# A change to a kernel

A Trainium2 kernel in raw Bass. Each change is traced through the code before it is run; then its result is given, and at the end why.

## The inputs

The reference program's inputs, by name, type and shape:

~~~text
x: float32 [16, 112, 256]
ctx_1024: float32 [16, 375, 256]
mask_1x1xSxS2_if1: int32 [1, 1, 112, 375]
mask_BxS2_bf1: bool [16, 375]
L0_attn_Wqkv: float32 [256, 768]
L0_attn_bqkv: float32 [768]
L0_attn_Wproj: float32 [256, 256]
L0_attn_bproj: float32 [256]
L0_attn_gamma: float32 []
L0_xattn_W_q: float32 [256, 256]
L0_xattn_W_k: float32 [256, 256]
L0_xattn_W_v: float32 [256, 256]
L0_xattn_W_o: float32 [256, 256]
L0_ffn_gate_w: float32 [256, 8]
L0_ffn_gate_b: float32 [8]
L0_ffn_w1: float32 [8, 256, 1024]
L0_ffn_b1: float32 [8, 1024]
L0_ffn_w2: float32 [8, 1024, 256]
L0_ffn_b2: float32 [8, 256]
L0_ffn_ws1: float32 [256, 1024]
L0_ffn_bs1: float32 [1024]
L0_ffn_ws2: float32 [1024, 256]
L0_ffn_bs2: float32 [256]
L1_attn_Wq: float32 [256, 256]
L1_attn_bq: float32 [256]
L1_attn_Wk: float32 [256, 256]
L1_attn_bk: float32 [256]
L1_attn_Wv: float32 [256, 256]
L1_attn_bv: float32 [256]
L1_attn_Wo: float32 [256, 256]
L1_attn_bo: float32 [256]
L1_attn_J_attn: float32 [16, 16, 16]
L1_attn_lambda_attn: float32 []
L1_xattn_W_q: float32 [256, 256]
L1_xattn_b_q: float32 [256]
L1_xattn_W_kv: float32 [256, 512]
L1_xattn_b_kv: float32 [512]
L1_xattn_W_o: float32 [256, 256]
L1_xattn_b_o: float32 [256]
L1_ffn_q_w: float32 [1024, 256]
L1_ffn_k_w: float32 [1024, 256]
L1_ffn_v_w: float32 [64, 256, 128]
L1_ffn_o_w: float32 [64, 128, 256]
L1_ffn_sel_v_w: float32 [64, 256]
L1_ffn_sel_o_w: float32 [64, 256]
L1_ffn_route_scale: float32 [1]
~~~

## The kernel

This version passes the check below. Parts that the changes do not touch are left out, as marked.

~~~python
from contextlib import ExitStack
import concourse.bass as bass
from concourse import mybir
F32 = mybir.dt.float32
F32R = mybir.dt.float32r
U8 = mybir.dt.uint8
I32 = mybir.dt.int32
ALU = mybir.AluOpType
ACT = mybir.ActivationFunctionType
AX = mybir.AxisListType
B, T, D = 16, 112, 256
TOK = B * T
P = 128
DC = D // P
S2 = 375
KT, KP = 3, 125
CB = 4
NC = B // CB
CT = CB * T
# ... lines 20 to 22 left out
ds = bass.ds
# ... lines 24 to 45 left out
class Chain:
    def __init__(self, engine, sem, base=0):
        self.engine, self.sem, self.base, self.n = engine, sem, base, 0
    def link(self, instruction, passed=None):
        self.n += 1
        instruction.then_inc(self.sem, 1)
        if passed is None:
            self.engine.wait_ge(self.sem, self.base + self.n)
        else:
            wait_apart(self.engine, passed, (self.sem, self.base + self.n))
def wait(engine, sem, count):
    if not isinstance(count, int) or count > 0:
        engine.wait_ge(sem, count)
def wait_apart(engine, passed, *waits):
    for sem, count in waits:
        wait(engine, sem, count)
    if not all(isinstance(count, int) for sem, count in waits):
        engine.sem_inc(passed, 1)
def split_product(nc, out, w, x, first=True, last=True):
    nc.tensor.matmul(out, w[0], x[0], start=first, stop=False)
# ... lines 66 to 71 left out
def stage_load(nc, x_in, x, xt, ident):
    with Stage(nc, "load") as s:
        ps = s.banks("ps", 4)
        loaded, ident_zero, ident_ready = s.sem("loaded"), s.sem("ident_zero"), s.sem("ident_ready")
        transposed, xt_ready = s.sem("transposed"), s.sem("xt_ready")
# ... lines 77 to 87 left out
        def _(pe):
            pe.wait_ge(loaded, 16)
            pe.wait_ge(ident_ready, 1)
            for c in range(NC):
                for d in range(DC):
                    n = c * DC + d
                    if n >= 4:
                        pe.wait_ge(xt_ready, n - 3)
# ... lines 96 to 100 left out
        def _(act):
            for n in range(NC * DC):
                c, d = n // DC, n % DC
                act.wait_ge(transposed, n + 1)
                nc.scalar.copy(xt[:, d, c * CT:(c + 1) * CT], ps[:, n % 4, 0:CT]).then_inc(xt_ready, 1)
def stage_decay_attention(nc, x, xt, ident, Wqkv, bqkv, Wproj, bproj, gamma):
    with Stage(nc, "decay") as s:
# ... lines 108 to 116 left out
        xs = s.sb("xs", [P, DC, CT])
        qk = s.sb("qk", [P, 4, CT])
# ... lines 119 to 126 left out
        o = s.sb("o", [P, DC, CT])
# ... lines 128 to 131 left out
        rstd = s.sb("rstd", [T, CB])
        xn = s.sb("xn", [T, CB, D])
        ps = s.banks("ps", 8)
        w_loaded, act_passed, dve_passed = s.sem("w_loaded"), s.sem("act_passed"), s.sem("dve_passed")
        gam_loaded, mask_ready, pool_chain = s.sem("gam_loaded"), s.sem("mask_ready"), s.sem("pool_chain")
        half_ready = s.sem("half_ready")
        xs_ready, qk_done, v_done, qk_ready = (s.sem(n) for n in ("xs_ready", "qk_done", "v_done", "qk_ready"))
        chain = s.sem("chain")
        s_done, shifted, exped, normed = s.sem("s_done"), s.sem("shifted"), s.sem("exped"), s.sem("normed")
        t_done, pt_ready, o_done, o_ready = (s.sem(n) for n in ("t_done", "pt_ready", "o_done", "o_ready"))
        y_done, var_ready, rstd_ready, xn_ready = (s.sem(n) for n in ("y_done", "var_ready", "rstd_ready", "xn_ready"))
# ... lines 143 to 148 stand in the diff
            sp.dma_start(wp[:], Wproj.rearrange("(c p) n -> p c n", p=P)).then_inc(w_loaded, 16)
            for m in range(4):
                sp.dma_start(qk_bias[:, m:m + 1], column(bqkv, m)).then_inc(w_loaded, 16)
            sp.dma_start(v_bias[:], rows(bqkv[2 * D:3 * D], T)).then_inc(w_loaded, 16)
            sp.dma_start(y_bias[:], rows(bproj, T)).then_inc(w_loaded, 16)
            sp.dma_start(gam[:], rows(gamma, T)).then_inc(gam_loaded, 16)
        @block.gpsimd
        def _(pool):
            c = Chain(pool, pool_chain)
            pool.memset(half[:], -0.5).then_inc(half_ready, 1)
            c.link(pool.iota(power[:], pattern=[[-1, T]], base=0, channel_multiplier=1,
                             allow_small_or_imprecise_dtypes=True))
            c.link(pool.tensor_scalar_max(power[:], power[:], 0.0))
            pool.wait_ge(gam_loaded, 16)
            c.link(pool.tensor_tensor(mask[:], gam[:].broadcast_to([T, T]), power[:], ALU.pow))
            pool.affine_select(out=mask[:], in_=mask[:], compare_op=ALU.is_ge, fill=0.0, base=0,
                               pattern=[[-1, T]], channel_multiplier=1).then_inc(mask_ready, 1)
            with pool.Fori(0, NC) as c:
                pool.wait_ge(var_ready, c + 1)
                pool.tensor_tensor(rstd[:], var[:], half[:], ALU.pow).then_inc(rstd_ready, 1)
                pool.wait_ge(xn_ready, c + 1)
                pool.tensor_copy(x[:, ds(c * CB, CB), :], xn[:]).then_inc(x_stored, 1)
# ... lines 171 to 199 stand in the diff
                        last = nc.tensor.matmul(ps[:, d, j * T:(j + 1) * T], v[:, j, d * P:(d + 1) * P],
                                                pt[:, j, :], start=True, stop=True)
                    last.then_inc(o_done, 1)
                pe.wait_ge(o_ready, DC * c + DC)
                for j in range(CB):
                    for k in range(DC):
                        last = nc.tensor.matmul(ps[0:T, 2 + j // 2, (j % 2) * D:(j % 2 + 1) * D],
# ... lines 207 to 247 stand in the diff
                ch.link(nc.vector.reduce_max(mx[:], sc[:], axis=AX.X))
                nc.vector.tensor_tensor(sc[:], sc[:], mx[:].unsqueeze(2).broadcast_to([T, CB, T]),
                                        ALU.subtract).then_inc(shifted, 1)
                dve.wait_ge(exped, c + 1)
                ch.link(nc.vector.reduce_sum(rs[:], e[:], axis=AX.X))
                ch.link(nc.vector.reciprocal(ri[:], rs[:]))
                nc.vector.tensor_tensor(pr[:], e[:], ri[:].unsqueeze(2).broadcast_to([T, CB, T]),
# ... lines 255 to 260 stand in the diff
                for j in range(CB):
                    last = nc.vector.bn_stats(st[:, j, :], y[:, j, :])
                ch.link(last, dve_passed)
                for j in range(CB):
                    last = nc.vector.bn_aggr(mv[:, j, :], st[:, j, :])
# ... lines 266 to 277 stand in the diff
        wraw = s.sb("wraw", [P, 4, DC, D])
        wt = [s.sb(f"w{n}", [P, DC, D]) for n in range(4)]
        w = [wt[n] if transposed[n] else wraw[:, n] for n in range(4)]
        qk_bias = s.sb("qk_bias", [P, 2, DC])
        v_bias = s.sb("v_bias", [P, D])
        o_bias = s.sb("o_bias", [T, D])
        half = s.sb("half", [T, 1])
        cx_raw = [s.sb(f"cx_raw{i}", [KP, KT, D]) for i in range(2)]
        cx = s.sb("cx", [P, DC, S2])
        PAIR = 2 * HD
        KEYS = S2 + S2 % 2
# ... lines 289 to 312 left out
        xn = s.sb("xn", [T, D])
        ps = s.banks("ps", 8)
# ... lines 315 to 324 left out
        s_done, s_max, exped, t_done = (s.sem(n) for n in ("s_done", "s_max", "exped", "t_done"))
# ... lines 326 to 328 left out
        xn_ready, xt_done, xt_ready, chain = (s.sem(n) for n in ("xn_ready", "xt_done", "xt_ready", "chain"))
        CHAIN = 5
# ... lines 331 to 334 left out
        def over_batches(engine, batch):
            batch(0, 0, True, False)
            with engine.Fori(0, (B - 2) // 2) as i:
# ... lines 338 to 340 left out
        def wait_front_read(engine, b, u):
            if u < 0:
                b, u = b - 1, u + UNITS
            if isinstance(b, int) and b < 0:
                return
            if u < 2:
                engine.wait_ge(f_act, b * ACT_UNITS + u + 1)
            else:
                engine.wait_ge(f_dve, b * DVE_UNITS + u - 1)
        def wait_turned_read(engine, b, h):
            if h < 0:
                b, h = b - 1, h + H
            if isinstance(b, int) and b < 0:
                return
            engine.wait_ge(pt_act if h % 2 == 1 else pt_dve, b * (H // 2) + h // 2 + 1)
        @block.sync
        def _(sp):
# ... lines 358 to 367 left out
            def load(b, parity):
                wait_apart(sp, sp_passed, (f_done, b * UNITS - 2 * UNITS + DC))
                sp.dma_start(cx_raw[parity][:], ctx[ds(b, 1)].rearrange("a (k p) d -> p (a k) d", p=KP))\
                  .then_inc(ctx_loaded[parity], 16)
                if mask_by_batch:
                    wait_apart(sp, sp_passed, (mask_ready, b - 1))
                    sp.dma_start(mask_raw[parity][:], mask[ds(b, 1)].broadcast_to([T, S2]))\
                      .then_inc(mask_loaded[parity], 16)
            def stack(b, parity):
# ... lines 377 to 385 left out
                wait_apart(sp, sp_passed, (s_done, (b - 1) * H))
                if isinstance(b, int) and b < 2:
# ... lines 388 to 403 left out
            with sp.Fori(0, (B - 4) // 2) as i:
# ... lines 405 to 413 left out
        def _(pool):
# ... lines 415 to 432 left out
            def batch(b, parity, first, last):
                if mask_by_batch and not last:
                    convert_mask(b + 1, 1 - parity)
                if not first:
                    normalise(b - 1)
            def normalise(b):
                pool.wait_ge(var_ready, b + 1)
                pool.tensor_tensor(rstd[:], var[:], half[:], ALU.pow).then_inc(rstd_ready, 1)
                pool.wait_ge(xn_ready, b + 1)
                pool.tensor_copy(x[:, ds(b, 1), :], xn[:].unsqueeze(1)).then_inc(x_stored, 1)
# ... lines 443 to 445 left out
        def _(pe):
# ... lines 447 to 455 left out
            def front(b, parity, u):
# ... lines 457 to 464 left out
                elif u in (2, 5):
# ... lines 466 to 472 left out
                    if u == 2:
                        for m in range(DC):
                            for k in range(DC):
                                last = nc.tensor.matmul(bank[:, D + m * T:D + (m + 1) * T],
                                                        w[QW][:, k, m * P:(m + 1) * P], xt[:, k, ds(b * T, T)],
# ... lines 478 to 483 left out
            def scores(b, parity, h):
# ... lines 485 to 489 left out
                nc.tensor.matmul(ps[0:T, SCORES + h % 2, 0:KEYS], q[parity][:, h // 2, h % 2, :],
                                 kk[parity][:, h // 2, :], start=True, stop=True).then_inc(s_done, 1)
# ... lines 492 to 498 left out
            def values(b, parity, h):
                wait_turned_read(pe, b, h)
                if h == 0:
                    wait(pe, o_read, b)
                r = h % 4 * 32
                for t in range(KT):
                    last = nc.tensor.matmul(ps[r:r + 32, OUT, h // 4 * T:(h // 4 + 1) * T], vv[parity][:, t, h, :],
                                            pt[:, h % NB, t * T:(t + 1) * T], start=t == 0, stop=t == KT - 1)
                last.then_inc(pv_done, 1)
            def tail(b, part):
# ... lines 509 to 525 left out
                else:
                    pe.wait_ge(xn_ready, b + 1)
                    for k in range(DC):
                        last = nc.tensor.transpose(ps[:, TAIL, k * T:(k + 1) * T], xn[:, k * P:(k + 1) * P], ident[0:T, 0:T])
                    last.then_inc(xt_done, 1)
            TAIL_AT = {6: 0, 8: 1, 10: 2, 14: 3}
            FRONT_AT = {0: 0, 1: 1, 4: 2, 5: 3, 7: 4, 10: 5}
            def batch(b, parity, first, last):
                for i in range(H):
# ... lines 535 to 537 left out
                    elif not first:
# ... lines 539 to 541 left out
                    if not first and i in TAIL_AT:
                        tail(b - 1, TAIL_AT[i])
                    if i >= VL:
                        values(b, parity, i - VL)
                    elif not first:
                        values(b - 1, 1 - parity, i - VL + H)
# ... lines 548 to 552 left out
            for h in range(H - VL, H):
                values(B - 1, 1, h)
# ... lines 555 to 557 left out
        def _(act):
            turned = [n for n in range(4) if transposed[n]]
            for i, n in enumerate(turned):
                act.wait_ge(w_turned, i + 1)
                nc.scalar.copy(w[n][:].rearrange("p a b -> p (a b)"), ps[:, n, :]).then_inc(w_ready, 1)
# ... lines 563 to 565 left out
            def front(b, parity, u):
                act.wait_ge(f_done, b * UNITS + u + 1)
                bank = ps[:, FRONT + u % 2, :]
                if u < 2:
                    nc.scalar.copy(cx[:, u, :], bank[:, 0:S2]).then_inc(f_act, 1)
# ... lines 571 to 585 left out
            def evacuate(b, h):
                act.wait_ge(t_done, b * H + h + 1)
                wait(act, pv_done, b * H + h - NB + 1)
                nc.scalar.copy(pt[:, h % NB, :], ps[0:KP, TURNED + h % 2, 0:KT * T]).then_inc(pt_act, 1)
            def tail(b, part):
                if part == 0:
                    act.wait_ge(pv_done, b * H + H)
                    wait(act, t1_done, b)
                    nc.scalar.copy(osb[:], ps[:, OUT, 0:4 * T]).then_inc(o_read, 1)
                elif part == 1:
                    act.wait_ge(t2_done, b + 1)
                    nc.scalar.copy(o[:].rearrange("p a b -> p (a b)"), ps[:, TAIL, 0:DC * T]).then_inc(o_ready, 1)
                else:
                    act.wait_ge(xt_done, b + 1)
                    nc.scalar.copy(xt[:, :, ds(b * T, T)], ps[:, TAIL, 0:DC * T].rearrange("p (a b) -> p a b", a=DC))\
                        .then_inc(xt_ready, 1)
            TAIL_AT = {5: 0, 9: 1, 15: 2}
            FRONT_AT = {0: 0, 1: 1, 4: 2, 5: 3, 7: 4}
            def batch(b, parity, first, last):
                for i in range(H):
                    if not first and TAIL_AT.get(i) == 0:
                        tail(b - 1, 0)
                    if (i - EL) % 2 == 1:
                        if i >= EL:
                            evacuate(b, i - EL)
                        elif not first:
# ... lines 612 to 615 left out
                    if not first and TAIL_AT.get(i, 0) > 0:
# ... lines 617 to 626 left out
        def _(dve):
            pre = Chain(dve, chain)
# ... lines 629 to 661 left out
            def maximum(b, parity, h):
                wait_apart(dve, dve_passed, (s_done, b * H + h + 1), (exped, b * H + h - NB + 1))
# ... lines 664 to 671 left out
            def tail(b, parity, part, ch):
# ... lines 673 to 678 left out
                elif part == 1:
                    ch.link(nc.vector.tensor_add(y[:].unsqueeze(1), x[:, ds(b, 1), :], o_bias[:].unsqueeze(1)))
# ... lines 681 to 685 left out
                else:
                    dve.wait_ge(rstd_ready, b + 1)
                    wait(dve, x_stored, b)
                    nc.vector.tensor_scalar(xn[:], y[:], mv[:, 0:1], rstd[:], ALU.subtract, ALU.mult).then_inc(xn_ready, 1)
            TAIL_AT = {7: 0, 11: 1, 13: 2}
            FRONT_AT = {5: 2, 6: 3, 8: 4, 10: 5}
            def batch(b, parity, first, last):
                ch = Chain(dve, chain, before if first else before + (b - 1) * CHAIN)
                for i in range(H):
# ... lines 695 to 699 left out
                    if not first and i in TAIL_AT:
                        tail(b - 1, 1 - parity, TAIL_AT[i], ch)
                    if (i - EL) % 2 == 0:
                        if i >= EL:
                            evacuate(b, i - EL)
                        elif not first:
                            evacuate(b - 1, i - EL + H)
                assert ch.n == (0 if first else CHAIN), ch.n
# ... lines 708 to 713 left out
            ch = Chain(dve, chain, before + (B - 1) * CHAIN)
            for part in range(3):
                tail(B - 1, 1, part, ch)
def stage_coupled_attention(nc, x, xt, ident, weights, biases, J, lam):
    with Stage(nc, "coupled") as s:
        QW, KW, VW, OW = range(4)
        GH = 4
        G = H // GH
# ... lines 722 to 731 left out
        xs = s.sb("xs", [P, DC, T])
# ... lines 733 to 754 left out
        xn = s.sb("xn", [T, D])
        ps = s.banks("ps", 8)
# ... lines 757 to 760 left out
        xs_ready, qk_done, v_done, j_done = (s.sem(n) for n in ("xs_ready", "qk_done", "v_done", "j_done"))
        qk_ready, tanh_ready, v_ready, qj_ready, k_ready = (s.sem(n) for n in ("qk_ready", "tanh_ready", "v_ready", "qj_ready", "k_ready"))
        s_done, shifted, exped, summed, t_done, pt_ready, pv_done = (
            s.sem(n) for n in ("s_done", "shifted", "exped", "summed", "t_done", "pt_ready", "pv_done"))
        o_read, t1_done, otok_ready, t2_done = (s.sem(n) for n in ("o_read", "t1_done", "otok_ready", "t2_done"))
        o_ready, y_done, var_ready, rstd_ready = (s.sem(n) for n in ("o_ready", "y_done", "var_ready", "rstd_ready"))
        xn_ready, xt_done, xt_ready, chain = (s.sem(n) for n in ("xn_ready", "xt_done", "xt_ready", "chain"))
        CHAIN = G + 5
        LOADS = 2 * DC + 3
        block = s.block()
        def over_batches(engine, batch):
            batch(0, 0, 0, False)
            batch(1, 1, 1, False)
            with engine.Fori(0, (B - 4) // 2) as i:
# ... lines 775 to 793 left out
        def _(pool):
            c = Chain(pool, pool_chain)
# ... lines 796 to 805 left out
            def normalise(b):
                pool.wait_ge(var_ready, b + 1)
                pool.tensor_tensor(rstd[:], var[:], half[:], ALU.pow).then_inc(rstd_ready, 1)
                pool.wait_ge(xn_ready, b + 1)
                pool.tensor_copy(x[:, ds(b, 1), :], xn[:].unsqueeze(1)).then_inc(x_stored, 1)
# ... lines 811 to 816 left out
        def _(pe):
# ... lines 818 to 825 left out
            def front(b, parity, u, which=(0, 1)):
                bank = ps[:, FRONT + u % 2, :]
                if u == 0:
                    pe.wait_ge(xs_ready, b + 1)
                    wait(pe, qj_ready, b)
                    for n in which:
                        for m in range(DC):
                            for k in range(DC):
                                last = nc.tensor.matmul(bank[:, (n * DC + m) * T:(n * DC + m + 1) * T],
                                                        w[(QW, KW)[n]][:, k, m * P:(m + 1) * P], xs[:, k, :],
# ... lines 836 to 838 left out
                elif u == 1:
                    wait(pe, v_ready, b)
                    for k in range(DC):
                        last = nc.tensor.matmul(bank[0:T, 0:D], xs[:, k, :], w[VW][:, k, :],
                                                start=k == 0, stop=k == DC - 1)
                    last.then_inc(v_done, 1)
                else:
                    pe.wait_ge(tanh_ready, 2 * b + 1)
                    if isinstance(b, int) and b == 0:
# ... lines 848 to 851 left out
            def scores(b, parity, g):
# ... lines 853 to 861 left out
                nc.tensor.matmul(bank, qj[parity][:, c, :], knm[parity][:, c, h:h + GH, :].rearrange("p a b -> p (a b)"),
                                 start=False, stop=True).then_inc(s_done, 1)
# ... lines 864 to 869 left out
            def values(b, parity, g):
                pe.wait_ge(pt_ready, b * G + g + 1)
                if g == 0:
                    wait(pe, o_read, b)
                    pe.wait_ge(v_ready, b + 1)
                for j in range(GH):
                    last = nc.tensor.matmul(ps[j * 32:j * 32 + 32, OUT, g * T:(g + 1) * T], vv[parity][:, g * GH + j, :],
                                            pt[:, g % NB, j, :], start=True, stop=True)
                last.then_inc(pv_done, 1)
            def tail(b, part):
# ... lines 880 to 896 left out
                else:
                    pe.wait_ge(xn_ready, b + 1)
                    for k in range(DC):
                        last = nc.tensor.transpose(ps[:, TAIL, k * T:(k + 1) * T], xn[:, k * P:(k + 1) * P], ident[0:T, 0:T])
                    last.then_inc(xt_done, 1)
            for u in range(3):
                front(0, 0, u)
            def steps(b, parity, before, last):
                for g in range(G):
# ... lines 906 to 910 left out
                    if g == 0:
                        if before == 2:
                            tail(b - 2, 3)
                        if before:
                            values(b - 1, 1 - parity, G - 2)
                        if not last:
                            front(b + 1, 1 - parity, 0, (0,))
                        if before:
                            values(b - 1, 1 - parity, G - 1)
                        if not last:
                            front(b + 1, 1 - parity, 0, (1,))
                    else:
                        if not last and g < 3:
                            front(b + 1, 1 - parity, g)
                        if g >= 2:
                            values(b, parity, g - 2)
# ... lines 927 to 931 left out
            values(B - 1, 1, G - 2)
            values(B - 1, 1, G - 1)
# ... lines 934 to 936 left out
        def _(act):
            for n in range(4):
                act.wait_ge(w_turned, n + 1)
                nc.scalar.copy(w[n][:].rearrange("p a b -> p (a b)"), ps[:, n, :]).then_inc(w_ready, 1)
            act.wait_ge(const_ready, 2)
            def front(b, parity, u):
                bank = ps[:, FRONT + u % 2, :]
                if u == 0:
                    wait(act, v_done, b)
                    nc.scalar.copy(xs[:], xt[:, :, ds(b * T, T)]).then_inc(xs_ready, 1)
                elif u == 1:
# ... lines 948 to 956 left out
                    last.then_inc(qk_ready, 1)
                    act.wait_ge(qk_ready, b + 1)
                    nc.scalar.activation(qn[:], q[parity][:], ACT.Tanh).then_inc(tanh_ready, 1)
                elif u in (2, 3):
                    wait(act, s_done, (b - 1) * G)
# ... lines 962 to 975 left out
            def evacuate(b, g):
                act.wait_ge(t_done, b * G + g + 1)
                wait(act, pv_done, b * G + g - NB + 1)
                nc.scalar.copy(pt[:, g % NB].rearrange("p a b -> p (a b)"), ps[0:T, TURNED + g % 2, 0:GH * T])\
                    .then_inc(pt_ready, 1)
            def tail(b, part):
                if part == 0:
                    act.wait_ge(pv_done, b * G + G)
                    wait(act, t1_done, b)
                    nc.scalar.copy(osb[:], ps[:, OUT, 0:4 * T]).then_inc(o_read, 1)
                elif part == 1:
                    act.wait_ge(t2_done, b + 1)
                    nc.scalar.copy(o[:].rearrange("p a b -> p (a b)"), ps[:, TAIL, 0:DC * T]).then_inc(o_ready, 1)
                else:
                    act.wait_ge(xt_done, b + 1)
                    nc.scalar.copy(xt[:, :, ds(b * T, T)], ps[:, TAIL, 0:DC * T].rearrange("p (a b) -> p a b", a=DC))\
                        .then_inc(xt_ready, 1)
# ... lines 993 to 1018 left out
        def _(dve):
# ... lines 1020 to 1023 left out
            def front(b, parity, u):
                if u == 0:
                    dve.wait_ge(v_done, b + 1)
                    nc.vector.tensor_add(vv[parity][:, :, 0:HD], ps[0:T, FRONT + 1, 0:D].rearrange("p (h d) -> p h d", d=HD),
                                         v_bias[:].rearrange("p (h d) -> p h d", d=HD)).then_inc(v_ready, 1)
                else:
                    dve.wait_ge(qk_ready, b + 1)
# ... lines 1031 to 1033 left out
            def shift(b, g, ch):
                dve.wait_ge(s_done, b * G + g + 1)
# ... lines 1036 to 1043 left out
            def tail(b, parity, part, ch):
# ... lines 1045 to 1050 left out
                elif part == 1:
                    ch.link(nc.vector.tensor_add(y[:].unsqueeze(1), x[:, ds(b, 1), :], o_bias[:].unsqueeze(1)))
# ... lines 1053 to 1057 left out
                else:
                    dve.wait_ge(rstd_ready, b + 1)
                    wait(dve, x_stored, b)
                    nc.vector.tensor_scalar(xn[:], y[:], mv[:, 0:1], rstd[:], ALU.subtract, ALU.mult).then_inc(xn_ready, 1)
            def batch(b, parity, before, last):
                ch = Chain(dve, chain, b * CHAIN - 5 if before else 0)
# ... lines 1064 to 1081 left out
            ch = Chain(dve, chain, B * CHAIN - 5)
# ... lines 1083 to 1085 left out
def split_tokens(nc, s, act, dve, xt, xh, xl, high_ready, low_ready):
    for c in range(NC):
        cols = slice(c * CT, (c + 1) * CT)
        if act is not None:
            nc.scalar.copy(xh[:, :, cols], xt[:, :, cols]).then_inc(high_ready, 1)
        if dve is not None:
            dve.wait_ge(high_ready, c + 1)
            nc.vector.tensor_sub(xl[:, :, cols], xt[:, :, cols], xh[:, :, cols].bitcast(F32)).then_inc(low_ready, 1)
def top_two(nc, chain, ramp, values, best, second, sel1, sel2, work, groups, E):
    def wide(v):
        return v[:].unsqueeze(2).broadcast_to([T, groups, E])
    for n, (top, sel) in enumerate(((best, sel1), (second, sel2))):
        chain.link(nc.vector.reduce_max(top[:], values[:], axis=AX.X))
        yield
        chain.link(nc.vector.tensor_tensor(sel[:], values[:], wide(top), ALU.is_equal))
# ... lines 1101 to 1107 left out
        if n == 0:
            chain.link(nc.vector.scalar_tensor_tensor(out=values[:], in0=sel[:], scalar=-3e38, in1=values[:],
                                                      op0=ALU.mult, op1=ALU.add))
            yield
def stage_moe_routes(nc, x, xt, ident, gate_w, gate_b, b2, bs2, comb_t, acc, E):
    with Stage(nc, "routes") as s:
# ... lines 1114 to 1121 left out
        ps = s.banks("ps", 8)
# ... lines 1123 to 1138 left out
        def _(pe):
            pe.wait_ge(loaded, 64)
            for b in range(B):
                for k in range(DC):
                    last = nc.tensor.matmul(ps[0:T, 0, b * E:(b + 1) * E], xt[:, k, b * T:(b + 1) * T], gw[:, k, :],
# ... lines 1144 to 1150 left out
            for c in range(NC):
                pe.wait_ge(comb_t_ready, c + 1)
                for m in range(DC):
# ... lines 1154 to 1156 left out
                    nc.tensor.matmul(ps[:, 5 + n % 2, 0:CT], b2_all[:, m * P:(m + 1) * P], comb_t[:, c * CT:(c + 1) * CT],
                                     start=True, stop=True).then_inc(bias_done, 1)
        @block.scalar
        def _(act):
            act.wait_ge(gap_ready, 1)
            nc.scalar.activation(share[:], work[:], ACT.Exp).then_inc(exped, 1)
            for c in range(NC):
                act.wait_ge(turned, c + 1)
                nc.scalar.copy(comb_t[:, c * CT:(c + 1) * CT], ps[0:E + 1, 1 + c, 0:CT]).then_inc(comb_t_ready, 1)
        @block.vector
        def _(dve):
            c = Chain(dve, chain_sem)
# ... lines 1169 to 1183 left out
            for n in range(NC * DC):
                dve.wait_ge(bias_done, n + 1)
                cols = slice(n // DC * CT, (n // DC + 1) * CT)
                nc.vector.tensor_add(acc[:, n % DC, cols], ps[:, 5 + n % 2, 0:CT], xt[:, n % DC, cols]).then_inc(acc_ready, 1)
def stage_moe(nc, x, xt, ident, w1, b1, w2, ws1, bs1, ws2, comb_t, acc, E, HID):
    HT = HID // P
    with Stage(nc, "moe") as s:
# ... lines 1191 to 1200 left out
        gate = s.sb("gate", [P, 2, CT])
        h32 = s.sb("h32", [P, 2, CT])
        hh, hl = (s.sb(n, [P, HT, CT], F32R) for n in ("hh", "hl"))
        part = s.sb("part", [P, DC, CT])
        ps = s.banks("ps", 8)
# ... lines 1206 to 1208 left out
        x_high, x_low, up_done, gelu_done, chain, h_ready, down_done = (
            s.sem(n) for n in ("x_high", "x_low", "up_done", "gelu_done", "chain", "h_ready", "down_done"))
# ... lines 1211 to 1219 left out
        def over_experts(engine, turn):
            turn(0, 0, True, False)
            with engine.Fori(0, (E - 2) // 2) as i:
# ... lines 1223 to 1227 left out
        def _(sp):
# ... lines 1229 to 1232 left out
            with sp.Fori(0, E) as e:
                sp.wait_ge(w_low, e * PIECES + PIECES)
                sp.dma_start(w1_raw[:].unsqueeze(1), w1[ds(e, 1)].rearrange("a (c p) n -> p a c n", p=P)).then_inc(w_loaded, 16)
                sp.dma_start(w2_raw[:].unsqueeze(1), w2[ds(e, 1)].rearrange("a (m p) n -> p a m n", p=P)).then_inc(w_loaded, 16)
# ... lines 1237 to 1240 left out
        def _(pe):
# ... lines 1242 to 1246 left out
            def up(t, parity, c, j):
                wait(pe, gelu_done, (t * NC + c) * HT + j - 1)
                for k in range(DC):
                    last = split_product(nc, ps[:, UP + j % 2, 0:CT], [w[:, k, j * P:(j + 1) * P] for w in w1s[parity]],
                                         [a[:, k, c * CT:(c + 1) * CT] for a in (xh, xl)], k == 0, k == DC - 1)
                last.then_inc(up_done, 1)
            def down(t, parity, c, j):
# ... lines 1254 to 1257 left out
                for m in range(DC):
                    last = split_product(nc, ps[:, DOWN + 2 * (c % 2) + m, 0:CT],
# ... lines 1260 to 1262 left out
            def turn(t, parity, first, last):
                pe.wait_ge(w_low, t * PIECES + PIECES)
                for c in range(NC):
                    pe.wait_ge(cm_ready, t + 1)
                    wait(pe, gate_ready, t * NC + c)
                    nc.tensor.matmul(ps[:, GATE, 0:CT], ones[:], cm[:, c * CT:(c + 1) * CT], start=True, stop=True)\
                        .then_inc(gate_done, 1)
                    for j in range(HT):
# ... lines 1271 to 1273 left out
                        elif not first:
# ... lines 1275 to 1281 left out
        def _(act):
            act.wait_ge(w_loaded, 32)
            split_tokens(nc, s, act, None, xt, xh, xl, x_high, x_low)
            for raw, high, low in pieces(0):
                nc.scalar.copy(high, raw).then_inc(w_high, 1)
            act.wait_ge(b_turned, 1)
            nc.scalar.copy(b1_all[:], ps[:, GATE, 0:(E + 1) * HT]).then_inc(b_ready, 1)
            act.wait_ge(b_ready, 1)
            def turn(t, parity, first, last):
                wait(act, gelu_done, t * NC * HT - NC * HT + 1)
                e = E if first else t - 1
                nc.scalar.copy(b1c[parity][:], b1_all[:, ds(e * HT, HT)]).then_inc(bc_ready, 1)
                act.wait_ge(bc_ready, t + 1)
                for c in range(NC):
                    for j in range(HT):
# ... lines 1297 to 1299 left out
                        nc.scalar.activation(h32[:, j % 2, :], ps[:, UP + j % 2, 0:CT], ACT.Gelu,
                                             bias=b1c[parity][:, j:j + 1]).then_inc(gelu_done, 1)
                        if j == 3:
                            act.wait_ge(gate_done, t * NC + c + 1)
                            wait(act, added, t * NC + c - 1)
                            nc.scalar.copy(gate[:, c % 2, :], ps[:, GATE, 0:CT]).then_inc(gate_ready, 1)
                        piece = next_piece(c, j)
                        if not last and piece is not None:
# ... lines 1308 to 1311 left out
                            nc.scalar.copy(high, raw).then_inc(w_high, 1)
            over_experts(act, turn)
        @block.vector
        def _(dve):
            nc.vector.tensor_scalar(cm[:], comb_t[:], ident[0:E + 1, E:E + 1], None, ALU.mult).then_inc(cm_ready, 1)
            split_tokens(nc, s, None, dve, xt, xh, xl, x_high, x_low)
# ... lines 1318 to 1320 left out
            def add(t, c, ch):
# ... lines 1322 to 1325 left out
                ch.link(nc.vector.tensor_tensor(part[:], ps[:, DOWN + 2 * (c % 2):DOWN + 2 * (c % 2) + 2, 0:CT],
                                                gate[:, c % 2, :].unsqueeze(1).broadcast_to([P, DC, CT]), ALU.mult))
                cols = slice(c * CT, (c + 1) * CT)
                nc.vector.tensor_add(acc[:, :, cols], acc[:, :, cols], part[:]).then_inc(added, 1)
            def turn(t, parity, first, last):
                for c in range(NC):
                    n = t * NC + c
                    ch = Chain(dve, chain, n * ITEM_LINKS - (min(n, 2) if first else 2))
                    for j in range(HT):
# ... lines 1335 to 1343 left out
                        if c == NC - 1 and j == HT - 1 and not last:
                            dve.wait_ge(gate_done, n + 1)
                            nc.vector.tensor_scalar(cm[:], comb_t[:], ident[0:E + 1, ds(t, 1)], None, ALU.mult)\
# ... lines 1347 to 1355 left out
def stage_moe_norm(nc, x, xt, ident, acc):
    with Stage(nc, "moenorm") as s:
# ... lines 1358 to 1362 left out
        ps = s.banks("ps", 8)
        turned, chain, half_ready, var_ready, rstd_ready, x_ready, xt_done, xt_ready = (
            s.sem(n) for n in ("turned", "chain", "half_ready", "var_ready", "rstd_ready", "x_ready", "xt_done", "xt_ready"))
# ... lines 1366 to 1377 left out
        def _(pe):
# ... lines 1379 to 1383 left out
            for c in range(NC):
                pe.wait_ge(x_ready, c + 1)
                for k in range(DC):
# ... lines 1387 to 1389 left out
                    last.then_inc(xt_done, 1)
        @block.scalar
        def _(act):
            for c in range(NC):
                for k in range(DC):
                    act.wait_ge(xt_done, c * DC + k + 1)
                    nc.scalar.copy(xt[:, k, c * CT:(c + 1) * CT], ps[:, 2 * c + k, 0:CT]).then_inc(xt_ready, 1)
# ... lines 1397 to 1422 left out
def stage_switch_logits(nc, xt, xh, xl, ident, sel_v_w, sel_o_w, ex):
    with Stage(nc, "switchlogits") as s:
        sel_rows = s.sb("sel_rows", [P, D])
        sel = s.sb("sel", [P, DC, P])
        ps = s.banks("ps", 5)
# ... lines 1428 to 1448 left out
        def _(act):
            act.wait_ge(sel_turned, 1)
            nc.scalar.copy(sel[:].rearrange("p a b -> p (a b)"), ps[:, 4, 0:D]).then_inc(sel_ready, 1)
# ... lines 1452 to 1483 left out
def stage_switch(nc, x, x_odd, xt, xh, xl, ident, q_w, k_w, v_w, o_w, route_scale, ex, HS, E, PW):
    SCALE = float(PW) ** -0.5
    EH = E // 2
    with Stage(nc, "switch") as s:
# ... lines 1488 to 1510 left out
        ps = s.banks("ps", 8)
# ... lines 1512 to 1520 left out
        def over_heads(engine, head, drain):
# ... lines 1522 to 1527 left out
        def chunk_of(h, b):
            c, step = b // CB - 1, b % CB
# ... lines 1530 to 1539 left out
        def _(sp):
# ... lines 1541 to 1544 left out
            def load_qk(h):
                sp.dma_start(qk_raw[:, 0, :], q_w[ds(h * PW, PW)]).then_inc(qk_loaded, 16)
                sp.dma_start(qk_raw[:, 1, :], k_w[ds(h * PW, PW)]).then_inc(qk_loaded, 16)
            def load_o(h):
                sp.dma_start(o_raw, o_w[ds(h * E, E)].rearrange("e p d -> p e d")).then_inc(o_loaded, 16)
# ... lines 1550 to 1573 left out
        def _(pe):
            def turn_weights(h):
                pe.wait_ge(qk_loaded, h * 32 + 32)
                wait(pe, qk_ready, h * NC * 2)
# ... lines 1578 to 1582 left out
            def queries(h, c):
                pe.wait_ge(qkw_low, h + 1)
                for n in range(2):
                    wait(pe, qk_ready, (h * NC + c) * 2 + n - 1)
# ... lines 1587 to 1590 left out
            def values(h, parity, b, halves):
                slot = h * B + b
                if b == 0:
                    pe.wait_ge(vw_low, h * DC + DC)
                for n in halves:
                    wait(pe, v_act, slot * 2 + n - 1)
                    for k in range(DC):
                        last = split_product(nc, ps[0:T, VALUES + n, :], [a[:, k, b * T:(b + 1) * T] for a in (xh, xl)],
                                             [a[:, k, n * EH * PW:(n + 1) * EH * PW] for a in vw[parity]],
                                             k == 0, k == DC - 1)
                    last.then_inc(values_done, 1)
# ... lines 1602 to 1612 left out
            def attend(chunk, c, step):
                if step == 0:
                    pe.wait_ge(qk_ready, chunk * 2 + 2)
# ... lines 1616 to 1620 left out
                    last.then_inc(s_done, 1)
# ... lines 1622 to 1654 left out
        def _(act):
            act.wait_ge(v_loaded, DC * 16)
            for raw, high, low in v_pieces(0):
                nc.scalar.copy(high, raw).then_inc(vw_high, 1)
            def weights_turned(h):
                act.wait_ge(qkw_turned, h + 1)
                nc.scalar.copy(qkw[0][:].rearrange("p a b -> p (a b)"), ps[:, QUERIES, :]).then_inc(qkw_high, 1)
            def queries(h, c):
                for n in range(2):
                    act.wait_ge(qk_done, (h * NC + c) * 2 + n + 1)
                    nc.scalar.copy(qk[:, n, c * CT:(c + 1) * CT], ps[:, QUERIES + n, 0:CT]).then_inc(qk_ready, 1)
            def values(h, parity, b):
                slot = h * B + b
                if b == 0:
                    act.wait_ge(chain, (h + 1) * LINKS)
                wait(act, v_ready, slot - 1)
                for n in range(2):
                    act.wait_ge(values_done, slot * 2 + n + 1)
                    for e in range(EH):
                        last = nc.scalar.activation(vt[:, b % 2, n * EH + e, :],
                                                    ps[0:T, VALUES + n, e * PW:(e + 1) * PW], ACT.Copy,
                                                    scale=chosen[parity][:, b, 0, n * EH + e:n * EH + e + 1])
                    last.then_inc(v_act, 1)
            def attend(chunk, c, step):
# ... lines 1679 to 1683 left out
                elif step == 1:
                    act.wait_ge(t_done, chunk + 1)
                    wait(act, c_done, chunk)
                    nc.scalar.copy(pt[:].rearrange("p a b -> p (a b)"), ps[0:T, TURNED, 0:CT]).then_inc(pt_ready, 1)
                elif step == 2:
                    act.wait_ge(c_done, chunk + 1)
                    nc.scalar.copy(cth[:, c * CT:(c + 1) * CT], ps[:, TURNED, 0:CT]).then_inc(ct_high, 1)
            def head(h, parity, first, last):
                for b in range(B):
# ... lines 1693 to 1699 left out
                    if b in V_AT and not last:
# ... lines 1701 to 1703 left out
                        nc.scalar.copy(high, raw).then_inc(vw_high, 1)
                    if b in O_AT:
# ... lines 1706 to 1708 left out
                        nc.scalar.copy(high, raw).then_inc(ow_high, 1)
# ... lines 1710 to 1715 left out
        def _(dve):
# ... lines 1717 to 1746 left out
            def attend(chunk, c, step, parity):
                if step == 0:
                    dve.wait_ge(s_done, chunk + 1)
# ... lines 1750 to 1764 left out
                elif step == 2:
                    dve.wait_ge(ct_high, chunk + 1)
                    nc.vector.tensor_sub(ctl[:, c * CT:(c + 1) * CT], ps[:, TURNED, 0:CT],
                                         cth[:, c * CT:(c + 1) * CT].bitcast(F32)).then_inc(ct_low, 1)
# ... lines 1769 to 1812 left out
        half_ready, chain, var_ready, rstd_ready, y_ready, stored = (
            s.sem(n) for n in ("half_ready", "chain", "var_ready", "rstd_ready", "y_ready", "stored"))
# ... lines 1815 to 1857 left out
def build(nc, i, out, stages=(1, 2, 3, 4, 5, 6)):
    with Stage(nc, "all") as s:
        x = s.sb("x", [T, B, D])
        xt = s.sb("xt", [P, DC, TOK])
        ident = s.sb("ident", [P, P])
# ... lines 1863 to 1929 left out
~~~

## The check

Each version is built for the chip and then run in the instruction-level simulator with its race detector on. The run must end, and the outputs must be finite and agree with the reference within bounds. A version can fail by a data race, a semaphore race, a deadlock, NaN or inf, wrong values, a read of memory that it has not written, or a refusal by the build. The simulator fills memory that was never written with NaN and refuses most reads of bytes that still belong to an earlier tile.

## Change 1, to the kernel above

~~~diff
--- before.py
+++ after.py
@@ -143,6 +143,11 @@
         xt_done, xt_ready, x_stored = s.sem("xt_done"), s.sem("xt_ready"), s.sem("x_stored")
         block = s.block()
         CHAIN = 12
+        def over_chunks(engine, step):
+            step(0, True, False)
+            with engine.Fori(1, NC - 1) as c:
+                step(c, False, False)
+            step(NC - 1, False, True)
         @block.sync
         def _(sp):
             sp.dma_start(w[:], Wqkv.rearrange("(c p) n -> p c n", p=P)).then_inc(w_loaded, 16)
@@ -171,29 +176,46 @@
         @block.tensor
         def _(pe):
             pe.wait_ge(w_loaded, 128)
-            with pe.Fori(0, NC) as c:
+            def project(c):
                 pe.wait_ge(xs_ready, c + 1)
                 for m in range(4):
                     for k in range(DC):
                         last = nc.tensor.matmul(ps[:, m, 0:CT], w[:, k, m * P:(m + 1) * P], xs[:, k, :],
                                                 start=k == 0, stop=k == DC - 1)
                     last.then_inc(qk_done, 1)
+                wait(pe, xt_ready, DC * c - DC)
+                if isinstance(c, int) and c == 1:
+                    pe.wait_ge(chain, CB)
                 for j in range(CB):
                     for k in range(DC):
                         last = nc.tensor.matmul(ps[0:T, 4 + j // 2, (j % 2) * D:(j % 2 + 1) * D],
                                                 xs[:, k, j * T:(j + 1) * T], w[:, k, 2 * D:3 * D],
                                                 start=k == 0, stop=k == DC - 1)
                 last.then_inc(v_done, 1)
+            def turn_out(c):
+                pe.wait_ge(xn_ready, c + 1)
+                for d in range(DC):
+                    for j in range(CB):
+                        last = nc.tensor.transpose(ps[:, 4 + d, j * T:(j + 1) * T],
+                                                   xn[:, j, d * P:(d + 1) * P], ident[0:T, 0:T])
+                    last.then_inc(xt_done, 1)
+            def step(c, first, last_chunk):
                 pe.wait_ge(qk_ready, 4 * c + 4)
                 for j in range(CB):
                     for k in range(DC):
                         last = nc.tensor.matmul(ps[0:T, 6, j * T:(j + 1) * T], qk[:, k, j * T:(j + 1) * T],
                                                 qk[:, 2 + k, j * T:(j + 1) * T], start=k == 0, stop=k == DC - 1)
                 last.then_inc(s_done, 1)
+                if not first:
+                    turn_out(c - 1)
+                if not last_chunk:
+                    project(c + 1)
                 pe.wait_ge(normed, c + 1)
                 for j in range(CB):
                     last = nc.tensor.transpose(ps[0:T, 7, j * T:(j + 1) * T], pr[:, j, :], ident[0:T, 0:T])
                 last.then_inc(t_done, 1)
+                if not last_chunk:
+                    pe.wait_ge(qk_ready, 4 * c + 8)
                 pe.wait_ge(pt_ready, c + 1)
                 for d in range(DC):
                     for j in range(CB):
@@ -207,41 +229,53 @@
                                                 o[:, k, j * T:(j + 1) * T], wp[:, k, :],
                                                 start=k == 0, stop=k == DC - 1)
                 last.then_inc(y_done, 1)
-                pe.wait_ge(xn_ready, c + 1)
-                for d in range(DC):
-                    for j in range(CB):
-                        last = nc.tensor.transpose(ps[:, 4 + d, j * T:(j + 1) * T],
-                                                   xn[:, j, d * P:(d + 1) * P], ident[0:T, 0:T])
-                    last.then_inc(xt_done, 1)
+            project(0)
+            over_chunks(pe, step)
+            turn_out(NC - 1)
         @block.scalar
         def _(act):
             act.wait_ge(w_loaded, 128)
-            with act.Fori(0, NC) as c:
-                nc.scalar.copy(xs[:], xt[:, :, ds(c * CT, CT)]).then_inc(xs_ready, 1)
+            def queries_keys(c):
                 for m in range(4):
                     act.wait_ge(qk_done, 4 * c + m + 1)
+                    if m == 0:
+                        wait(act, s_done, c)
                     nc.scalar.activation(qk[:, m, :], ps[:, m, 0:CT], ACT.Identity,
                                          bias=qk_bias[:, m:m + 1]).then_inc(qk_ready, 1)
+            def store_turned(c):
+                for d in range(DC):
+                    wait_apart(act, act_passed, (xt_done, DC * c + d + 1))
+                    nc.scalar.copy(xt[:, d, ds(c * CT, CT)], ps[:, 4 + d, 0:CT]).then_inc(xt_ready, 1)
+            def step(c, first, last_chunk):
+                if not last_chunk:
+                    wait_apart(act, act_passed, (v_done, c + 1))
+                    nc.scalar.copy(xs[:], xt[:, :, ds((c + 1) * CT, CT)]).then_inc(xs_ready, 1)
+                if not first:
+                    store_turned(c - 1)
                 act.wait_ge(shifted, c + 1)
                 nc.scalar.activation(e[:], sc[:], ACT.Exp, scale=1.0 / 16.0).then_inc(exped, 1)
+                if not last_chunk:
+                    queries_keys(c + 1)
                 act.wait_ge(t_done, c + 1)
                 nc.scalar.copy(pt[:].rearrange("p a b -> p (a b)"), ps[0:T, 7, 0:CT]).then_inc(pt_ready, 1)
                 for d in range(DC):
                     act.wait_ge(o_done, DC * c + d + 1)
                     nc.scalar.copy(o[:, d, :], ps[:, d, 0:CT]).then_inc(o_ready, 1)
-                for d in range(DC):
-                    wait_apart(act, act_passed, (xt_done, DC * c + d + 1))
-                    nc.scalar.copy(xt[:, d, ds(c * CT, CT)], ps[:, 4 + d, 0:CT]).then_inc(xt_ready, 1)
+            nc.scalar.copy(xs[:], xt[:, :, 0:CT]).then_inc(xs_ready, 1)
+            queries_keys(0)
+            over_chunks(act, step)
+            store_turned(NC - 1)
         @block.vector
         def _(dve):
             dve.wait_ge(w_loaded, 128)
             dve.wait_ge(mask_ready, 1)
             dve.wait_ge(half_ready, 1)
-            with dve.Fori(0, NC) as c:
-                ch = Chain(dve, chain, c * CHAIN)
+            def values(c, ch):
                 dve.wait_ge(v_done, c + 1)
                 for j in range(CB):
                     ch.link(nc.vector.tensor_add(v[:, j, :], ps[0:T, 4 + j // 2, (j % 2) * D:(j % 2 + 1) * D], v_bias[:]))
+            def step(c, first, last_chunk):
+                ch = Chain(dve, chain, CB + c * CHAIN)
                 dve.wait_ge(s_done, c + 1)
                 ch.link(nc.vector.tensor_tensor(sc[:], ps[0:T, 6, 0:CT].rearrange("p (a b) -> p a b", a=CB),
                                                 mask[:].unsqueeze(1).broadcast_to([T, CB, T]), ALU.mult))
@@ -255,6 +289,9 @@
                                         ALU.mult).then_inc(normed, 1)
                 ch.link(nc.vector.tensor_tensor(y[:], x[:, ds(c * CB, CB), :],
                                                 y_bias[:].unsqueeze(1).broadcast_to([T, CB, D]), ALU.add))
+                if not last_chunk:
+                    dve.wait_ge(o_done, DC * c + DC)
+                    values(c + 1, ch)
                 dve.wait_ge(y_done, c + 1)
                 ch.link(nc.vector.tensor_add(y[:].rearrange("p (a b) d -> p a (b d)", a=2), ps[0:T, 2:4, :],
                                              y[:].rearrange("p (a b) d -> p a (b d)", a=2)))
@@ -266,12 +303,16 @@
                 ch.link(last)
                 nc.vector.tensor_scalar_add(var[:], mv[:, :, 1], EPS).then_inc(var_ready, 1)
                 dve.wait_ge(rstd_ready, c + 1)
+                if not first:
+                    dve.wait_ge(xt_done, DC * c)
                 for j in range(CB):
                     last = nc.vector.tensor_scalar(xn[:, j, :], y[:, j, :], mv[:, j, 0:1], rstd[:, j:j + 1],
                                                    ALU.subtract, ALU.mult)
                 last.then_inc(xn_ready, 1)
                 dve.wait_ge(x_stored, c + 1)
-                assert ch.n == CHAIN, ch.n
+                assert ch.n == CHAIN - (CB if last_chunk else 0), ch.n
+            values(0, Chain(dve, chain))
+            over_chunks(dve, step)
 def stage_cross_attention(nc, name, x, xt, ident, ctx, weights, transposed, biases, mask, mask_by_batch):
     with Stage(nc, name) as s:
         QW, KW, VW, OW = range(4)
~~~

### Trace

1. Hunks in order.
 - Hunk 1 adds `over_chunks`: step 0, `Fori(1, NC - 1)`, step NC-1. NC = 4, so trips are 0; 1, 2; 3.
 - Hunk 2 (PE) splits out `project` (banks 0-3 and 4-5, reads xs) and `turn_out` (banks 4-5, reads xn), moves `turn_out(c-1)` and `project(c+1)` between the scores and the pr transposes, and adds waits on xt_ready, chain and qk_ready.
 - Hunk 3 (PE tail, ACT, start of DVE) has ACT prefetch xs, store the turned chunk c-1, and do `queries_keys(c+1)` after the exp. DVE gets `values`, and Chain base `CB + c*CHAIN`.
 - Hunk 4 (DVE) puts `values(c+1, ch)` after y's bias add, behind o_done.
 - Hunk 5 (DVE) adds an xt_done wait before xn, changes the assert, and emits the prologue `values(0, ...)`.
 No tile, shape or PSUM allocation changes.

2. Chain counts. The prologue makes CB = 4 links with base 0, so chain reaches 4. A step links sc, max, sum, reciprocal and the y bias add (5), values (4), the y add, bn_stats and bn_aggr (3): 12. The old body totalled 12 with values in front. Step 0 starts at 4, step 1 at 16, step 2 at 28, step 3 at 40. The last makes 8, and the assert has 12 - 4 = 8. Order inside a step is emission order, so base + n matches.

3. xs. ACT's prologue writes chunk 0. Step c waits `(v_done, c + 1)` and then copies chunk c+1. The v matmuls are the last readers of xs in `project(c)`; MATMULs complete in program order per the Trainium skill's TensorE page, so the q/k matmuls are covered too. PE waits `xs_ready, c + 1` inside project: project(1) needs 2, given by ACT step 0. Trip 2 copies chunk 3 and trip 3 skips. The copy reads xt columns of c+1 while stores touch c-1, so these are disjoint.

4. Do banks 0-3 get overwritten early by project(c+1)? In step 0 they hold q/k of chunk 0; PE has waited qk_ready >= 4. In step 1 they hold o(0) in banks 0-1 and y(0) in banks 2-3. PE waited `o_ready, DC * c + DC` in step 0 for the former. For the latter `turn_out(0)` waits xn_ready >= 1, and DVE issues xn only after linking the y add. Step 2 is alike with xn_ready >= 2. Then o(c) writes banks 0-1 over q(c+1), and y(c) writes 2-3 over k(c+1): `pe.wait_ge(qk_ready, 4 * c + 8)` stands before both. In step 3 the q/k of chunk 3 were drained at qk_ready 16, waited in step 2 and again at the scores.

5. Banks 4-5 carry v and the turned output alternately.
 - project(0): count DC*0-DC = -2, `wait` skips; banks are fresh.
 - project(1): called with the integer 0+1, count 0 skips, and `c == 1` gives chain >= 4. That is all four reads of v(0) by DVE, and only DVE links that chain in these lines.
 - turn_out(0) in step 1 overwrites v(1). It waits xn_ready >= 1; DVE step 0 ran values(1), each linked, before xn(0).
 - project(2) in step 1 waits xt_ready >= 2: both copies of store_turned(0). project(3) in step 2 waits 4.
 - Step 3 does turn_out(2) and then no project, hence no xt_ready wait before turn_out(3). Is bank 4 still being read by store_turned(2)? ACT issues those stores before exp(3), and its queue is strict FIFO. PE later waits pt_ready 4 and o_ready 8, signalled by subsequent ACT work. DVE's xn(3) is after exped 4, and turn_out(3) waits xn_ready 4. Also, DVE in step 3 waits `xt_done, DC * c` = 6 before xn. The order comes from ACT's in-order execution; nothing can pass the two earlier copies.

6. qk buffer. queries_keys(c+1) writes it after exp(c), with `wait(act, s_done, c)` at m = 0: for chunk 1 that is s_done >= 1, so scores(0) have read it. Scores(c+1) wait qk_ready 4(c+1)+4. In the prologue the zero count skips.

7. v buffer. values(c+1) overwrites v while o(c) reads it. `dve.wait_ge(o_done, DC * c + DC)` covers both d loops: step 0 needs 2, step 2 needs 6. PE's o(c+1) has no direct wait on v, but pt_ready(c+1) follows t_done, normed(c+1), and DVE program order after the linked values(c+1). For chunk 0 the prologue links precede normed 1.

8. xn buffer. DVE writes xn(c) after `xt_done, DC * c`, which is every transpose of chunks 0..c-1 (step 1: 2; step 3: 6). Pool's reader is closed by `x_stored, c + 1` ending the step before. pr is rewritten in step c after DVE waited y_done for c-1, which PE issues after the pr transposes. sc, e, pt and o: DVE waits exped before moving on; shifted(c) follows pr(c-1) in DVE order with links completed after it; ACT rewrites pt and o only after o_done and t_done of its chunk, and PE issued those after reading the former contents.

9. Banks 6 and 7. Scores(c) overwrite bank 6, read by DVE's mask multiply of c-1; PE waited normed >= c already. The pr transposes overwrite bank 7 after pt_ready for c-1. During store_turned, bank 4 may be read while PE writes bank 5: separate banks. queries_keys on bank m runs beside PE writes to bank m+1 or to 4-5. No bank is shared by two engines.

10. Is there a cycle of waits? Step 0: PE scores need ACT prologue; project(1) needs ACT's xs copy (after v_done 1) and DVE's four links (after v_done 1). ACT waits shifted 1, DVE's own path from s_done 1. queries_keys(1) needs project(1)'s qk_done, which needs nothing after it. PE then waits normed 1, qk_ready 8, pt_ready 1. ACT reaches pt after queries_keys, with t_done already issued before PE's qk_ready wait. DVE waits o_done 2, then v_done 2, already issued. Then y, var, Pool's rstd, and xn(0): free of xt_done.
 Step 1: ACT store_turned(0) waits xt_done; PE reaches turn_out(0) after scores(1), needing xn_ready 1 from DVE step 0, which needs only y_done 1 and Pool. DVE in step 1 waits xt_done >= 2, issued well before. project(2) waits xt_ready 2, and ACT performs those stores ahead of exp(1). No cycle. Step 3 drops the prefetches; the trailing turn_out(3) and store_turned(3) pair at xt_done 7 and 8.

11. Semaphores and operands. Each name in the added waits rises from one engine in order (xt_ready ACT, chain DVE, o_done PE), and waits are thresholds on monotone counts. The new register-addressed xs copy uses `wait_apart` with act_passed, as the store does; integer trips simply omit the bump. DVE's dynamic `x[:, ds(c * CB, CB), :]` keeps its old neighbour in front. Offsets like (c+1)*CT at c = 2 give 3*448..1792 = TOK, in bounds. The operands themselves are the old instructions, so engines and memories remain legal. Stage lines 143 onward declare xt_ready beyond print, but its increments existed before.

12. Weighing. Every moved producer has a matching wait and no cycle appears. The riskiest access is turn_out(NC-1) onto banks 4-5 without an xt_ready wait, closed by `pe.wait_ge(xn_ready, c + 1)` through exp(3), which follows the stores on ACT. Next is project(1) on v(0), closed by `pe.wait_ge(chain, CB)`. Remaining doubt is the detector's view of that FIFO order and hidden lines. The forecast is a pass.

Verdict before the run: it passes the check (chance of passing: 88 in 100).

### Result

The version passed the check.

## Why change 1 passed

A near version failed with a data race:

~~~text
PsumBankConflict: PSUM bank conflict (core 0): DVE READ(decay_ps) and the earlier PE WRITE(decay_ps) both use PSUM bank 4, partitions 0-31, and nothing orders them: the earlier instruction is PE instruction #68 and engine DVE is only synchronized with PE instructions through #48.
Prior Instruction I-231 :  PE Matmult out=[dt.float32@decay_ps_set+2304:[[4096, 112], [1, 256]]] in=[dt.float32@decay_w_set+1280:[[1536, 128], [1, 256]], dt.float32@decay_xs_set+560:[[896, 128], [1, 112]]] start_tensor_calc=False stop_tensor_calc=True tile_size=(128, 128) tile_position=(0, 0) 
[cut]
~~~

From that version to this one:

~~~diff
--- before.py
+++ after.py
@@ -185,4 +185,6 @@
                     last.then_inc(qk_done, 1)
                 wait(pe, xt_ready, DC * c - DC)
+                if isinstance(c, int) and c == 1:
+                    pe.wait_ge(chain, CB)
                 for j in range(CB):
                     for k in range(DC):
~~~

The easiest place to break is PSUM banks 4 and 5 when `project(c + 1)` is moved ahead of the rest of the step. The v matmuls of chunk 1 write the banks from which DVE's `values(0, Chain(dve, chain))` reads v of chunk 0.

`wait(pe, xt_ready, DC * c - DC)` cannot help at c = 1, because its count is 0 and `wait` skips it. The scores' wait on `qk_ready` covers ACT alone. `pe.wait_ge(chain, CB)` closes it: each of the four `tensor_add` reads is a link, so count 4 means all have finished.

The near version lacks that wait. Its message names a DVE read and a PE write in bank 4. Offset 2304 is 4 * 512 + 256, and xs offset 560 is 448 + 112, so the write is the v matmul for j = 1, k = 1. From #48 to #68 are 20 instructions, matching 8 scores, 8 q/k and 4 v matmuls. The writer is thus likely in `project(1)` and the reader likely a `tensor_add` on v of chunk 0; the message prints no read instruction.

Later chunks are covered: `turn_out` waits `xn_ready`, which DVE raises after the linked reads, and `project` then waits `xt_ready`.

The rule, in the message and the Trainium skill's PSUM page: two engines must not touch one bank and quadrant unordered.

The trace in hindsight. The forecast was right. Step 5 decided it: at `project(1)` the `xt_ready` count is 0, and chain >= 4 covers the four reads. Step 12 ranked this access second, though the near run shows it is the one that breaks.

One step is false. Step 11 says "Stage lines 143 onward declare xt_ready beyond print"; the first context line of the change's opening hunk prints `xt_done, xt_ready, x_stored = s.sem("xt_done")` and the rest.

The recounts hold: bases 4, 16, 28, 40; 12 links, 8 in the last step; waits `xt_done` 2 to 6; `qk_ready` 16.

Step 5's order for `turn_out(NC - 1)` rests on ACT finishing in order. The pass settles the detector's view of that, not the chip's.

To carry over. When a software-pipelined loop moves the next chunk's matmuls ahead of this chunk's drain, check the first trips of each reused PSUM bank. A wait whose count is zero there protects nothing, so an early reader must be ordered in some other way, as the `chain` wait does here.
